# A change to a kernel

A Trainium2 kernel in raw Bass. Each change is traced through the code before it is run; then its result is given, and at the end why.

## The inputs

From the reference program:

~~~python
kernel_name = 'mk_xattn_seq_d2_seqx_r8_d05f78'
~~~

The reference program's inputs, by name, type and shape:

~~~text
x: float32 [16, 256, 160]
ctx_2048: float32 [16, 64, 256]
fside_S_0: float32 [256]
L0_xattn_W_q: float32 [160, 160]
L0_xattn_W_k: float32 [256, 160]
L0_xattn_W_v: float32 [256, 160]
L0_xattn_W_k_ip: float32 [256, 160]
L0_xattn_W_v_ip: float32 [256, 160]
L0_xattn_W_out: float32 [160, 160]
L0_xattn_b_out: float32 [160]
L1_xattn_Wq: float32 [160, 160]
L1_xattn_Wk: float32 [160, 256]
L1_xattn_Wv: float32 [160, 256]
L1_xattn_Wk_ip: float32 [160, 256]
L1_xattn_Wv_ip: float32 [160, 256]
L1_xattn_Wo: float32 [160, 160]
L1_xattn_bo: float32 [160]
~~~

## The kernel

This version passes the check below. Parts that the changes do not touch are left out, as marked.

~~~python
from contextlib import ExitStack
import numpy as np
import concourse.bass as bass
from concourse import mybir
F32 = mybir.dt.float32
BF16 = mybir.dt.bfloat16
ALU = mybir.AluOpType
ACT = mybir.ActivationFunctionType
AX_X = mybir.AxisListType.X
B, S, C, E, T = 16, 256, 160, 256, 64
H, D = 20, 8
N_IP = 4
PAIRS, R = H // 2, 2 * D
HC = C // 2
HP = PAIRS // 2
ROWS = B * S
NT = (T - N_IP, T)
# ... lines 18 to 23 left out
KR = 16 * len(Q_PARTS)
KM = KR + 4
V_COLS, NUM0, SUM0, QUAD0, VW_COLS = 16, 16, 24, 26, 32
KE = 2
IP_ROW = 32
Z1 = IP_ROW + H * N_IP
STEPS_UNROLLED = 4
N_G = 2 * B
C_ID, C_KHH, C_MV0, C_MV1, C_MHH0, C_MHH1, C_QSEL, C_MVH, C_ONE, C_END = np.cumsum(
    [0, 128, 2, 16, 16, 2, 2, VW_COLS, 2 * H, 128]).tolist()
def constants():
# ... lines 35 to 38 left out
    for layer, (mv, mhh) in enumerate(((C_MV0, C_MHH0), (C_MV1, C_MHH1))):
# ... lines 40 to 45 left out
    for half in range(2):
        for ch in range(HC):
            c[ch, C_MVH + half * H + (half * HC + ch) // D] = 1
    c[:, C_ONE:C_ONE + 128] = 1
    rows = np.zeros((2, 4, 128), np.float32)
    for layer in range(2):
        for part in range(2):
            for hh in range(2):
                rows[layer, 2 * part + hh, hh * NT[layer]:(hh + 1) * NT[layer]] = 1
    bf16 = mybir.dt.np(BF16)
    return c, rows.astype(bf16), np.eye(128).astype(bf16)
class At:
    def __init__(self, base, i=None):
        self.base, self.i = base, i
    def n(self, mul=1, add=0):
        v = self.base * mul + add
        return v if self.i is None else self.i * (STEPS_UNROLLED * mul) + v
    def block(self, mul=1, add=0):
        v = self.base // 2 * mul + add
        return v if self.i is None else self.i * (STEPS_UNROLLED // 2 * mul) + v
    def plus(self, k):
        return At(self.base + k, self.i)
    @property
    def layer(self):
        return self.base // B
def need(eng, sem, n):
    if not isinstance(n, int) or n > 0:
        eng.wait_ge(sem, n)
# ... lines 74 to 124 stand in the diff
            else:
                continue
            f = (w, t + d, k)
            order.append((t, f))
            plan[f] = bank, last.get(bank)
            last[bank] = f
    return order, plan
def xattn_kernel(nc, xT, ctxT, ctx0, ctx1, side, WQ, WK, WKIP, WV, WVIP, WO0, WREM, WOP, WO1, BO,
                 consts, ones_rows, ident16, outT):
    order, plan = bank_users()
    with ExitStack() as stack:
        def sb(name, shape, dt=F32):
            return stack.enter_context(nc.sbuf_tensor(name, shape, dt))
        def sem(name):
            return stack.enter_context(nc.semaphore(name))
        cst = sb("cst", [128, C_END])
        id16 = sb("id16", [128, 128], BF16)
        wq = [sb(f"wq{n}", [HC, 2, C]) for n in range(2)]
        wk = [sb(f"wk{n}", [128, KE, C]) for n in range(2)]
        wkip, wvip = sb("wkip", [128, KE, C]), sb("wvip", [128, KE, C])
        wv1 = sb("wv1", [128, KE, C])
        wo0 = sb("wo0", [128, C])
        wrem = sb("wrem", [Z1, C])
        wop = sb("wop", [HC, 2, C])
        wo1 = sb("wo1", [HC, 2, C])
# ... lines 150 to 153 left out
        kt = [sb(f"kt{n}", [HC, 2, B, T]) for n in range(2)]
# ... lines 155 to 158 left out
        qp = sb("qp", [HC, 3, 2, 2 * S], BF16)
        qr = sb("qr", [HC, 2 * S])
        kmk = sb("kmk", [HC, 2, 2, 128])
        kp = sb("kp", [HC, 3, 2, 2, 128], BF16)
        krem = sb("krem", [HC, 2, 2, 128])
# ... lines 164 to 167 left out
        mt = sb("mt", [4 * PAIRS, 2, S], BF16)
# ... lines 169 to 174 left out
        cw = sb("cw", [128, 2, KE, M2[0] + T + C])
        cw1 = sb("cw1", [128, 2, KE, M2[1]])
        vpb = sb("vpb", [HC, 2, 2, Z1])
        wz = sb("wz", [Z1, 2, C])
# ... lines 179 to 182 left out
        zt = sb("zt", [128, 2, S])
        e40 = sb("e40", [128, 8, 2 * H])
        e160 = sb("e160", [128, 3, 2 * H, N_IP])
        ps = stack.enter_context(nc.psum_tensor("ps", [128, 8, 512], F32))
        w_in, rest_in = sem("w_in"), sem("rest_in")
# ... lines 188 to 191 left out
        setup_ps, setup_sb, inv_step, simw_made = sem("setup_ps"), sem("setup_sb"), sem("inv_step"), sem("simw_made")
        q_ps, q_h, q_r, q_m, q_l = (sem(f"q_{n}") for n in ("ps", "h", "r", "m", "l"))
        k_mask, k_h, k_r, k_m, k_l = (sem(f"k_{n}") for n in ("mask", "h", "r", "m", "l"))
# ... lines 195 to 197 left out
        sc_ps, red_done, m_hi, m_lo, mt_ps, mt_sb = (
            sem(n) for n in ("sc_ps", "red_done", "m_hi", "m_lo", "mt_ps", "mt_sb"))
        st_ps, exp_done, u_ps, w_done, core_done = (sem(n) for n in ("st_ps", "exp_done", "u_ps", "w_done", "core_done"))
        vk_ps, v_made, sim_made, gram_made, simv_made = (
            sem(n) for n in ("vk_ps", "v_made", "sim_made", "gram_made", "simv_made"))
        vpb_made, vw_ps, wz_made = sem("vpb_made"), sem("vw_ps"), sem("wz_made")
        ot_sb, ot_ps, r_made, stat_made, z_made = (sem(n) for n in ("ot_sb", "ot_ps", "r_made", "stat_made", "z_made"))
# ... lines 205 to 207 left out
        pool_chain, act_chain = sem("pool_chain"), sem("act_chain")
        zt_ps, zt_sb, y_ps, y_sb, out_done = (sem(n) for n in ("zt_ps", "zt_sb", "y_ps", "y_sb", "out_done"))
        ident = cst[:, C_ID:C_ID + 128]
        def stats(lo, hi):
            return stat[:, :, :, lo:hi].rearrange("p t a c -> p (t a) c")
        def by_head(ap):
# ... lines 214 to 219 stand in the diff
                return q_r, a.n(1, 1)
            if what == "ot":
                return z_made, a.n(2, k + 1)
            if what == "sc":
                return red_done, a.n(6, 6 if k == 4 else k + 1)
            if what == "vk":
                return (gram_made if a.layer == 0 else v_made), a.n(1, 1)
            return {"mt": mt_sb, "zt": zt_sb, "vw": wz_made, "y": y_sb}[what], a.n(1, 1)
        def bank_of(what, a, k):
            return plan[what, a.base, k][0]
        def claim_bank(pe, what, a, k):
            if a.i is None:
                bank, before = plan[what, a.base, k]
                if before:
                    pe.wait_ge(*consumed(before, At(before[1])))
                return bank
            bank, before = plan[what, a.base + STEPS_UNROLLED, k]
            pe.wait_ge(*consumed(before, At(before[1] - STEPS_UNROLLED, a.i)))
            assert bank == plan[what, a.base, k][0]
            return bank
        def run(steps, stages, before_loop=None):
            def body(t):
                for what, d, k in stages_of(steps, t.base):
                    stages[what](t.plus(d), k)
            def program(eng):
                t = FIRST_STEP
                while t <= LAST_STEP:
                    if t in LOOPS:
                        if before_loop:
                            before_loop(t)
                        with eng.Fori(0, LOOPS[t]) as i:
                            for u in range(STEPS_UNROLLED):
                                body(At(t + u, i))
                        t += STEPS_UNROLLED * LOOPS[t]
                    else:
# ... lines 255 to 260 stand in the diff
            sp.dma_start(x[:, :, 0:2 * S], xT[:, :, 0:2 * S]).then_inc(x_in[0], 16)
            sp.dma_start(wq[0][:, :, :], WQ[0]).then_inc(w_in, 16)
            sp.dma_start(cst[:, :], consts).then_inc(w_in, 16)
            sp.dma_start(wvip[:, :, :], WVIP).then_inc(kv_in[1], 16)
            for n in range(2):
                for slot in range(2):
                    for b2 in range(2):
                        sp.dma_start(ks[n][KR:KM, slot, :, b2, :],
                                     ones_rows[n].unsqueeze(1).broadcast_to([4, PAIRS, 128])).then_inc(rows_in, 16)
            for n in range(2):
                sp.dma_start(cw[:, n, :, M2[0] + T:], WV[0]).then_inc(rest_in, 16)
            sp.dma_start(id16[:, :], ident16).then_inc(rest_in, 16)
            sp.dma_start(x[:, :, 2 * S:4 * S], xT[:, :, 2 * S:4 * S]).then_inc(x_in[1], 16)
            sp.dma_start(wk[1][:, :, :], WK[1]).then_inc(rest_in, 16)
            sp.dma_start(wop[:, :, :], WOP).then_inc(rest_in, 16)
            sp.dma_start(wrem[:, :], WREM).then_inc(rest_in, 16)
# ... lines 277 to 281 left out
            sp.dma_start(wv1[:, :, :], WV[1]).then_inc(rest_in, 16)
            sp.dma_start(x[:, :, 4 * S:], xT[:, :, 4 * S:]).then_inc(x_in[2], 16)
            def load_context(a, _):
                n = a.base % 2
                dst, src, first = ((cw[:, n, :, 0:M2[0] + T], ctx0, 0) if a.layer == 0
                                   else (cw1[:, n, :, :], ctx1, B))
                batch = fixed(sp, a.n(1, -first))
                need(sp, vk_ps, a.n(1, -1))
                sp.dma_start(dst, src[bass.ds(batch, 1)].rearrange("o p k t -> (o p) k t")).then_inc(cw_in[n], 16)
            def store(a, _):
                c = fixed(sp, a.n(S, -ROWS))
                sp.wait_ge(y_sb, a.n(1, 1))
                sp.dma_start(outT[:, :, bass.ds(c, S)], x[:, :, bass.ds(c, S)]).then_inc(out_done, 16)
            def stack_keys(a, _):
                sp.wait_ge(k_l, a.block(1, 1))
                slot = a.base // 2 % 2
                for j, part in enumerate(K_PARTS):
                    sp.dma_start(ks[a.layer][16 * j:16 * j + 16, slot, :, :, :], kp[:, part]).then_inc(k_stacked, 16)
            def stack_queries(a, _):
                sp.wait_ge(q_l, a.n(1, 1))
                slot = a.base // 2 % 2
                for j, part in enumerate(Q_PARTS):
                    sp.dma_start(qs[16 * j:16 * j + 16, slot, :, :], qp[:, part]).then_inc(q_stacked, 16)
            def stack_maxima(a, _):
                sp.wait_ge(mt_sb, a.n(1, 1))
                slot, b2 = a.base // 2 % 2, a.base % 2
                sp.dma_start(qs[KR:KM, slot, :, b2 * S:(b2 + 1) * S], mt[:, b2, :]).then_inc(m_stacked[b2], 16)
            run(SP_STEP, {"cwd": load_context, "outd": store, "kd": stack_keys, "qd": stack_queries,
                          "mtd": stack_maxima})(sp)
            sp.wait_ge(out_done, 16 * B)
        @block.tensor
        def _(pe):
            def accumulate(out, pairs_, sem_=None, **kw):
                for n, (l, r) in enumerate(pairs_):
                    last = nc.tensor.matmul(out, l, r, start=(n == 0), stop=(n == len(pairs_) - 1), **kw)
                if sem_ is not None:
                    last.then_inc(sem_, 1)
# ... lines 319 to 333 left out
            def setup(a, _):
# ... lines 335 to 337 left out
                pe.wait_ge(w_in, 32)
# ... lines 339 to 341 left out
            def keys1(a, _):
                pe.wait_ge(setup_sb, 8)
# ... lines 344 to 346 left out
            def q(a, _):
                half, lay = a.base % 2, a.layer
                if lay == 0:
                    if a.base == 0:
                        pe.wait_ge(w_in, 32)
                        pe.wait_ge(x_in[0], 16)
                    elif a.base == 2:
                        pe.wait_ge(x_in[1], 16)
                    elif a.base == 4:
                        pe.wait_ge(x_in[2], 16)
                else:
                    pe.wait_ge(y_sb, a.block(2, 2 - B))
                bank = claim_bank(pe, "q", a, 0)
                rows = bass.ds(a.block(2 * S, -lay * ROWS), 2 * S)
                accumulate(ps[0:HC, bank, :], [(wq[lay][:, h, half * HC:(half + 1) * HC], x[:, h, rows])
                                               for h in range(2)], q_ps)
            def sc(a, f):
                slot, b2 = a.base // 2 % 2, a.base % 2
                if f == 0:
                    pe.wait_ge(q_stacked, a.block(16 * len(Q_PARTS), 16 * len(Q_PARTS)))
                    pe.wait_ge(k_stacked, a.block(16 * len(K_PARTS), 16 * len(K_PARTS)))
                bank = claim_bank(pe, "sc", a, f)
                units = [(f // 2, 4 * (f % 2) + n) for n in range(4)] if f < 4 else [(n // 2, 8 + n % 2) for n in range(4)]
                for n, (tile, pair) in enumerate(units):
                    c = b2 * S + tile * 128
                    last = nc.tensor.matmul(ps[:, bank, n * 128:(n + 1) * 128], qs[0:KR, slot, pair, c:c + 128],
                                            ks[a.layer][0:KR, slot, pair, b2, :], start=True, stop=True)
                last.then_inc(sc_ps, 1)
            def mt_(a, _):
                pe.wait_ge(m_lo, a.n(1, 1))
                if a.base == 0:
                    pe.wait_ge(rest_in, 16 * 12)
                bank = claim_bank(pe, "mt", a, 0)
                for tile in range(2):
                    last = nc.tensor.matmul(ps[0:4 * PAIRS, bank, tile * 128:(tile + 1) * 128],
                                            mc[:, tile].rearrange("p a b c -> p (a b c)"), id16[:, :], start=True, stop=True)
                last.then_inc(mt_ps, 1)
            def st(a, c):
                slot, b2, m = a.base // 2 % 2, a.base % 2, M2[a.layer]
                if c == 0:
                    pe.wait_ge(m_stacked[b2], a.block(16, 16))
                    if a.base in (0, B):
                        pe.wait_ge(rows_in, 16 * 8)
                if a.base == 0 and c == 0:
                    pe.wait_ge(setup_sb, 12)
                need(pe, exp_done, a.n(5, c - 1))
                for n in range(2):
                    pair = 2 * c + n
                    last = nc.tensor.matmul(ps[0:m, 2 + (a.base + c) % 2, n * S:(n + 1) * S],
                                            ks[a.layer][0:KM, slot, pair, b2, 0:m],
                                            qs[0:KM, slot, pair, b2 * S:(b2 + 1) * S], start=True, stop=True)
                last.then_inc(st_ps, 1)
            def u(a, c):
# ... lines 400 to 402 left out
                need(pe, w_done, a.n(5, c - 1))
                nc.tensor.matmul(ps[0:M2[0], 4 + (a.base + c) % 2, :], gram[:, a.base % 2, :],
                                 pt[0:M2[0], a.base % 2, 2 * c:2 * c + 2, :].rearrange("p a b -> p (a b)"),
                                 start=True, stop=True).then_inc(u_ps, 1)
            def out_of(pair):
                j, grp = pair % 4, pair // 4
                return ps[32 * j:32 * j + VW_COLS, 6 + grp // 2, (grp % 2) * S:(grp % 2 + 1) * S]
            def group(grp):
                return range(4 * grp, min(4 * grp + 4, PAIRS))
            def pv(a, grp):
                if grp == 0:
                    need(pe, ot_sb, a.n(1, 0))
                    if a.base == 0:
                        pe.wait_ge(setup_sb, 12)
                    pe.wait_ge(v_made if a.layer else simv_made, a.n(1, 1))
# ... lines 418 to 423 stand in the diff
                                            pt[0:m, a.base % 2, pair, :], start=(grp != 1),
                                            stop=(a.layer == 1), skip_group_check=True)
                if grp == 2 and a.layer == 1:
                    last.then_inc(core_done, 1)
            def quad(a, grp):
                pe.wait_ge(w_done, a.n(5, (2, 4, 5)[grp]))
                for pair in group(grp):
                    last = nc.tensor.matmul(out_of(pair), cst[0:M2[0], C_QSEL:C_QSEL + VW_COLS],
                                            wt[:, a.base % 2, pair, :], start=False, stop=True, skip_group_check=True)
                if grp == 2:
                    last.then_inc(core_done, 1)
            def vk(a, _):
                n = a.base % 2
# ... lines 437 to 453 stand in the diff
                for grp in range(3):
                    p = 32 * len(group(grp))
                    last = nc.tensor.transpose(ps[:, bank, grp * 128:grp * 128 + p],
                                               ots[0:p, grp, tile * 128:(tile + 1) * 128], cst[0:p, C_ID:C_ID + p])
                last.then_inc(ot_ps, 1)
            def zt_(a, _):
                if a.layer == 0:
                    pe.wait_ge(ip_z, a.n(1, 1))
                pe.wait_ge(z_made, a.n(2, 2))
                bank = claim_bank(pe, "zt", a, 0)
                for tile in range(2):
                    for h, (lo, hi) in enumerate(((0, 128), (128, C + H * N_IP)) if a.layer == 0 else ((0, HC), (HC, C))):
                        last = nc.tensor.transpose(ps[0:hi - lo, bank, h * S + tile * 128:h * S + (tile + 1) * 128],
                                                   z[:, a.base % 2, tile, lo:hi], ident)
                last.then_inc(zt_ps, 1)
            def y(a, _):
                pe.wait_ge(zt_sb, a.n(1, 1))
                if a.layer == 0:
                    pe.wait_ge(wz_made, a.n(1, 1))
                bank = claim_bank(pe, "y", a, 0)
                for mh in range(2):
                    cols = slice(mh * HC, (mh + 1) * HC)
                    if a.layer == 0:
                        ops = [(wo0[:, cols], zt[:, 0, :]), (wz[:, a.base % 2, cols], zt[0:Z1, 1, :])]
                    else:
                        ops = [(wo1[:, h, cols], zt[0:HC, h, :]) for h in range(2)]
# ... lines 480 to 486 stand in the diff
        @block.scalar
        def _(act):
            nc.scalar.preload_act_table_set("natural_log_exp_and_others")
            for n in range(2):
                cols = slice(n * 8 * T, (n + 1) * 8 * T)
                act.dma_start(ca[:, :, cols], ctxT[:, :, cols]).then_inc(c_in[n], 16)
# ... lines 493 to 495 left out
            def keep_keys(layer, n, first):
                for half in range(2):
                    act.wait_ge(setup_ps, first + half)
                    nc.scalar.copy(kt[layer][:, half, 8 * n:8 * n + 8, 0:NT[layer]],
                                   ps[0:HC, 2 + 2 * half + n, :].rearrange("p (b t) -> p b t", t=T)[:, :, 0:NT[layer]]
                                   ).then_inc(setup_sb, 1)
            keep_keys(0, 0, 1)
            act.wait_ge(setup_ps, 4)
            for half in range(2):
                nc.scalar.copy(kt[0][:, half, :, T - N_IP:],
                               ps[0:HC, 6, half * 64:(half + 1) * 64].rearrange("p (b t) -> p b t", t=N_IP)).then_inc(setup_sb, 1)
            def setup(a, _):
                keep_keys(0, 1, 5)
                act.wait_ge(setup_ps, 9)
                nc.scalar.copy(vipt[:, :, :, :].rearrange("p h b t -> p (h b t)"), ps[0:HC, 7, 0:128]).then_inc(setup_sb, 1)
                nc.scalar.copy(inv[:, 0, :], ps[:, 7, 128:192]).then_inc(setup_sb, 1)
            def iplen(a, _):
# ... lines 513 to 516 left out
            def keys1(a, _):
                for n in range(2):
                    keep_keys(1, n, 10 + 2 * n)
            def otev(a, _):
# ... lines 521 to 523 left out
                nc.scalar.copy(ots[0:64, 2, :], ps[0:64, 7, 0:S]).then_inc(ot_sb, 1)
            def qh(a, _):
                half = a.base % 2
                act.wait_ge(q_ps, a.n(1, 1))
                need(act, q_stacked, a.block(16 * len(Q_PARTS), 0))
                nc.scalar.copy(qp[:, 0, half, :], ps[0:HC, bank_of("q", a, 0), :]).then_inc(q_h, 1)
            def qm(a, _):
                act.wait_ge(q_r, a.n(1, 1))
                nc.scalar.copy(qp[:, 1, a.base % 2, :], qr[:, :]).then_inc(q_m, 1)
            def kh(a, _):
                act.wait_ge(k_mask, a.block(1, 1))
                need(act, k_stacked, a.block(16 * len(K_PARTS), 0))
                nc.scalar.copy(kp[:, 0, :, :, :].rearrange("p a b c -> p (a b c)"), kmk[:, :, :, :].rearrange("p a b c -> p (a b c)")).then_inc(k_h, 1)
            def km(a, _):
                act.wait_ge(k_r, a.block(1, 1))
                nc.scalar.copy(kp[:, 1, :, :, :].rearrange("p a b c -> p (a b c)"), krem[:, :, :, :].rearrange("p a b c -> p (a b c)")).then_inc(k_m, 1)
            def exp(a, c):
                m = M2[a.layer]
                act.wait_ge(st_ps, a.n(5, c + 1))
                if c == 0:
                    need(act, core_done, a.n(1, -1))
                nc.scalar.activation(pt[0:m, a.base % 2, 2 * c:2 * c + 2, :].rearrange("p a b -> p (a b)"),
                                     ps[0:m, 2 + (a.base + c) % 2, :], ACT.Exp, scale=SCALE).then_inc(exp_done, 1)
            def rsq(a, _):
                act.wait_ge(ip_q2, a.n(1, 1))
                nc.scalar.activation(e40[:, 2, :], e40[:, 1, :], ACT.Ln).then_inc(act_chain, 1)
                act.wait_ge(act_chain, a.n(1, 2))
                nc.scalar.activation(e40[:, 3, :], e40[:, 2, :], ACT.Exp, scale=-0.5).then_inc(ip_rsq, 1)
            def ipe(a, _):
                act.wait_ge(ip_less, a.n(1, 1))
                nc.scalar.activation(e160[:, 2, :, :], e160[:, 1, :, :], ACT.Exp).then_inc(ip_exp, 1)
            def mtev(a, _):
                act.wait_ge(mt_ps, a.n(1, 1))
                need(act, m_stacked[a.base % 2], a.block(16, 0))
                nc.scalar.copy(mt[:, a.base % 2, :], ps[0:4 * PAIRS, bank_of("mt", a, 0), 0:S]).then_inc(mt_sb, 1)
            def ztev(a, _):
                act.wait_ge(zt_ps, a.n(1, 1))
                need(act, y_ps, a.n(1, 0))
                bank = bank_of("zt", a, 0)
                if a.layer == 0:
                    nc.scalar.copy(zt[:, 0, :], ps[:, bank, 0:S])
                    nc.scalar.copy(zt[0:Z1, 1, :], ps[0:Z1, bank, S:2 * S]).then_inc(zt_sb, 1)
                else:
                    nc.scalar.copy(zt[0:HC, :, :], ps[0:HC, bank, :].rearrange("p (a b) -> p a b", a=2)).then_inc(zt_sb, 1)
            run(ACT_STEP, {"otev": otev, "qh": qh, "qm": qm, "kh": kh, "km": km, "exp": exp, "rsq": rsq, "ipe": ipe,
                           "mtev": mtev, "ztev": ztev, "setup": setup, "iplen": iplen, "keys1": keys1})(act)
        @block.vector
        def _(dve):
            for n in range(2):
                nc.vector.memset(vb[n][:, :, :, :], 0.0).then_inc(zeroed, 1)
            nc.vector.memset(vpb[:, :, :, 0:IP_ROW], 0.0).then_inc(zeroed, 1)
            dve.wait_ge(c_in[0], 32)
            dve.wait_ge(c_in[1], 16)
            ipc = ca[:, :, :].rearrange("p k (b t) -> p k b t", t=T)[:, :, :, T - N_IP:]
            for e in range(KE):
                last = nc.vector.tensor_tensor(ipsq[:, e, :].rearrange("p (b t) -> p b t", t=N_IP), ipc[:, e], ipc[:, e], ALU.mult)
            last.then_inc(sq_made, 1)
            dve.wait_ge(w_in, 32)
            dve.wait_ge(zeroed, 3)
            for n, col in ((0, C_MHH0), (1, C_MHH1)):
                for ring in range(2):
                    nc.vector.tensor_copy(vb[n][:, ring, :, SUM0:SUM0 + 2],
                                          cst[0:M2[n], col:col + 2].unsqueeze(1).broadcast_to([M2[n], PAIRS, 2])).then_inc(vsum, 1)
            def qr_(a, _):
                half = a.base % 2
                dve.wait_ge(q_h, a.n(1, 1))
                need(dve, q_l, a.n(1, 0))
                nc.vector.tensor_tensor(qr[:, :], ps[0:HC, bank_of("q", a, 0), :], qp[:, 0, half, :],
                                        ALU.subtract).then_inc(q_r, 1)
            def w(a, c):
# ... lines 594 to 597 left out
                nc.vector.tensor_tensor(wt[:, r, 2 * c:2 * c + 2, :].rearrange("p a b -> p (a b)"),
                                        ps[0:M2[0], 4 + (a.base + c) % 2, :],
                                        pt[0:M2[0], r, 2 * c:2 * c + 2, :].rearrange("p a b -> p (a b)"),
                                        ALU.mult).then_inc(w_done, 1)
            def on(a, tile):
                dve.wait_ge(ot_ps, a.n(2, tile + 1))
                o = ps[:, bank_of("ot", a, tile), 0:PAIRS * VW_COLS].rearrange("p (a c) -> p a c", c=VW_COLS)
# ... lines 605 to 612 left out
                nc.vector.tensor_tensor(z[:, a.base % 2, tile, 0:C].rearrange("p (a b c) -> p a b c", b=2, c=D),
                                        o[:, :, 0:R].rearrange("p a (b c) -> p a b c", c=D),
                                        rs[:, tile, :, :].unsqueeze(3).broadcast_to([128, PAIRS, 2, D]),
                                        ALU.mult).then_inc(z_made, 1)
            def red(a, f):
                nt = NT[a.layer]
# ... lines 619 to 629 left out
            def neg(a, _):
# ... lines 631 to 633 left out
                nc.vector.tensor_scalar(mc[:, :, 0, :, :], src, -1.0, None, ALU.mult).then_inc(m_hi, 1)
                dve.wait_ge(m_hi, a.n(1, 1))
                for tile in range(2):
                    last = nc.vector.scalar_tensor_tensor(mc[:, tile, 1, :, :], src[:, tile], -1.0, mc[:, tile, 0, :, :],
                                                          ALU.mult, ALU.subtract)
                last.then_inc(m_lo, 1)
            def ipa(a, _):
                dve.wait_ge(stat_made, a.n(2, 2))
                need(dve, ip_fused, a.n(1, 0))
                nc.vector.scalar_tensor_tensor(by_head(e40[:, 0, :]), stats(8, 10), EPS2, stats(8, 10),
                                               ALU.mult, ALU.mult).then_inc(ip_least, 1)
# ... lines 645 to 648 left out
                nc.vector.tensor_scalar(e40[:, 0, :], e40[:, 1, :], -0.5, None, ALU.mult).then_inc(ip_half, 1)
            def ipm(a, _):
                dve.wait_ge(ip_fused, a.n(1, 1))
                nc.vector.tensor_reduce(e40[:, 7, :], e160[:, 0, :, :], AX_X, ALU.max).then_inc(ip_max, 1)
            def ipr(a, _):
                dve.wait_ge(ip_exp, a.n(1, 1))
                nc.vector.tensor_reduce(e40[:, 5, :], e160[:, 2, :, :], AX_X, ALU.add).then_inc(ip_sum, 1)
                dve.wait_ge(ip_sum, a.n(1, 1))
                nc.vector.reciprocal(e40[:, 6, :], e40[:, 5, :]).then_inc(ip_rec, 1)
            def vprep(a, _):
# ... lines 659 to 665 stand in the diff
                                        ALU.mult).then_inc(v_made, 1)
                if lay:
                    return
                if a.base == 0:
                    dve.wait_ge(simw_made, 1)
                need(dve, simv_made, a.n(1, 0))
                nc.vector.tensor_tensor(sim8[:, :, :], o[:, NT[0]:T].unsqueeze(1).broadcast_to([m, 2, N_IP]),
                                        simw[:, bass.ds(a.n(), 1), :, :].rearrange("p o h n -> p (o h) n"),
                                        ALU.mult).then_inc(sim_made, 1)
                nc.vector.tensor_tensor(gram[:, r, :].rearrange("p (h t) -> p h t", h=2),
                                        o[:, 0:NT[0]].unsqueeze(1).broadcast_to([m, 2, NT[0]]),
                                        cst[0:m, C_MHH0:C_MHH0 + 2].unsqueeze(2).broadcast_to([m, 2, NT[0]]),
                                        ALU.mult).then_inc(gram_made, 1)
                dve.wait_ge(sim_made, a.n(1, 1))
                nc.vector.tensor_copy(vb[0][:, r, :, NUM0:NUM0 + 8],
                                      sim8[:, :, :].rearrange("p a b -> p (a b)").unsqueeze(1).broadcast_to([m, PAIRS, 8])
                                      ).then_inc(simv_made, 1)
# ... lines 683 to 689 stand in the diff
                bank = bank_of("y", a, 0)
                rows = bass.ds(a.n(S, -a.layer * ROWS), S)
                for mh in range(2):
# ... lines 693 to 699 stand in the diff
            tt = nc.gpsimd.tensor_tensor
            def iplen(a, _):
                pool.wait_ge(setup_sb, 8)
                nc.gpsimd.tensor_scalar(inv[:, 0, :], inv[:, 0, :], EPS2, None, ALU.max).then_inc(inv_step, 1)
                pool.wait_ge(inv_step, 2)
                tt(inv[:, 2, :], inv[:, 1, :], inv[:, 1, :], ALU.mult).then_inc(inv_step, 1)
                pool.wait_ge(inv_step, 3)
                tt(inv[:, 2, :], inv[:, 2, :], inv[:, 0, :], ALU.mult).then_inc(inv_step, 1)
                pool.wait_ge(inv_step, 4)
                nc.gpsimd.tensor_scalar(inv[:, 2, :], inv[:, 2, :], -0.5 * SEM_SCALE, 1.5 * SEM_SCALE,
                                        ALU.mult, ALU.add).then_inc(inv_step, 1)
                pool.wait_ge(inv_step, 5)
                tt(inv[:, 3, :], inv[:, 2, :], inv[:, 1, :], ALU.mult).then_inc(inv_step, 1)
                pool.wait_ge(inv_step, 6)
                pool.wait_ge(w_in, 32)
                for hh in range(2):
# ... lines 716 to 755 stand in the diff
            IPC = 7
            def ipb(a, _):
                pool.wait_ge(ip_half, a.n(1, 1))
                pool.wait_ge(ip_rsq, a.n(1, 1))
                r, r2, r15 = e40[:, 3, :], e40[:, 4, :], e40[:, 2, :]
                raw = ipraw[:, a.base % 4, :, :, :].rearrange("p t a (h n) -> p (t a h) n", n=N_IP)
                ins = tt(r2, r, r, ALU.mult)
                nc.gpsimd.tensor_scalar(r15, r, 1.5, None, ALU.mult)
                nc.gpsimd.tensor_scalar(e160[:, 1, :, :], raw, SCALE, None, ALU.mult)
                linked(a, IPC, 1, ins)
                linked(a, IPC, 2, tt(r2, r2, e40[:, 0, :], ALU.mult))
                linked(a, IPC, 3, tt(r2, r2, r, ALU.mult))
                linked(a, IPC, 4, tt(r2, r2, r15, ALU.add))
                linked(a, IPC, 5, tt(e160[:, 0, :, :].rearrange("p (a h) n -> p a h n", h=2),
                                     stats(0, 8).rearrange("p a (h n) -> p a h n", h=2),
                                     by_head(r2).unsqueeze(3).broadcast_to([128, 2 * PAIRS, 2, N_IP]), ALU.mult))
                tt(e160[:, 0, :, :], e160[:, 0, :, :], e160[:, 1, :, :], ALU.add).then_inc(ip_fused, 1)
            def ipd(a, _):
                pool.wait_ge(ip_max, a.n(1, 1))
                tt(e160[:, 1, :, :], e160[:, 0, :, :], e40[:, 7, :].unsqueeze(2).broadcast_to([128, 2 * H, N_IP]),
                   ALU.subtract).then_inc(ip_less, 1)
            def ipz(a, _):
# ... lines 778 to 781 left out
                linked(a, IPC, 6, tt(share, share, fside[:, :].unsqueeze(2).broadcast_to([128, 2, H]), ALU.mult))
                need(pool, zt_ps, a.n(1, -1))
                for tile in range(2):
                    ins = tt(z[:, a.base % 2, tile, C:].rearrange("p (a n) -> p a n", n=N_IP), e160[:, 2, tile * H:(tile + 1) * H, :],
                             e40[:, 6, tile * H:(tile + 1) * H].unsqueeze(2).broadcast_to([128, H, N_IP]), ALU.mult)
# ... lines 787 to 790 left out
            def vpb_(a, _):
                if a.base == 0:
                    pool.wait_ge(zeroed, 3)
                need(pool, vw_ps, a.n(1, -1))
                for half in range(2):
                    last = tt(vpb[:, a.base % 2, half, IP_ROW:].rearrange("p (h n) -> p h n", n=N_IP),
                              vipt[:, half, bass.ds(a.n(), 1), :].broadcast_to([HC, H, N_IP]),
# ... lines 798 to 804 stand in the diff
           L1_xattn_Wo, L1_xattn_bo):
    import concourse.bacc as bacc
    from concourse.bass_utils import run_bass_kernel_spmd
    def tiles(w, p):
        w = np.asarray(w)
        return w.reshape(-1, p, w.shape[1]).transpose(1, 0, 2)
    perm = np.arange(C).reshape(HP, 2, R).transpose(1, 2, 0).ravel()
    wq0, wq1 = np.asarray(L0_xattn_W_q)[:, perm], np.asarray(L1_xattn_Wq).T[:, perm]
    wk0, wk1 = np.asarray(L0_xattn_W_k)[:, perm], np.asarray(L1_xattn_Wk).T[:, perm]
    ctx = np.asarray(ctx_2048).transpose(0, 2, 1).reshape(B, KE, 128, T).transpose(0, 2, 1, 3)
    text = ctx[..., :NT[0]]
    wo = np.asarray(L0_xattn_W_out)
    wrem = np.zeros((Z1, C), np.float32)
    wrem[:C - 128] = wo[128:]
    consts, ones_rows, ident16 = constants()
    data = {
        "xT": np.asarray(x).reshape(ROWS, 2, HC).transpose(2, 1, 0),
        "ctxT": ctx.transpose(1, 2, 0, 3).reshape(128, KE, B * T),
        "ctx0": np.concatenate([text, text, ctx], axis=3),
        "ctx1": np.concatenate([ctx, ctx], axis=3),
        "side": np.asarray(fside_S_0).reshape(2, 128).T,
# ... lines 826 to 828 left out
        "WV": np.stack([tiles(L0_xattn_W_v, 128), tiles(np.asarray(L1_xattn_Wv).T, 128)]),
# ... lines 830 to 849 left out
~~~

## The check

Each version is built for the chip and then run in the instruction-level simulator with its race detector on. The run must end, and the outputs must be finite and agree with the reference within bounds. A version can fail by a data race, a semaphore race, a deadlock, NaN or inf, wrong values, a read of memory that it has not written, or a refusal by the build. The simulator fills memory that was never written with NaN and refuses most reads of bytes that still belong to an earlier tile. The race detector takes semaphore waits and drains, with what follows from them, as order. Queue order serves between TensorE's matmuls and transposes, except in the row-tile case below; on another engine it does not order a compute instruction's write after an earlier compute instruction's read, whatever the distance. It also counts as data races, when nothing orders them, two engines on one PSUM bank and 32-partition quadrant, reads included; two matmuls from different row tiles of one tiling mode into one bank and quadrant; and two Pool instructions in which different Q7 cores both read or both write the same 16 partitions, the cores being counted from each operand's start partition. A wait on an engine's compute instruction covers its earlier compute instructions. Most reads of SBUF or PSUM bytes last written under another tensor's name are refused, padding included.

## Change 1, to the kernel above

~~~diff
--- before.py
+++ after.py
@@ -74,51 +74,64 @@
 def fixed(eng, v):
     return v if isinstance(v, int) else eng.snap(v)
 PE_STEP = [
-    [("st", 0, 0), ("st", 0, 1), ("y", -2, 0), ("u", 0, 0), ("st", 0, 2), ("q", 3, 0), ("setup", 3, 0), ("u", 0, 1),
-     ("sc", 1, 0), ("st", 0, 3), ("sc", 1, 1), ("u", 0, 2), ("pv", 0, 0), ("sc", 1, 2), ("st", 0, 4), ("quad", 0, 0),
-     ("sc", 1, 3), ("u", 0, 3), ("sc", 1, 4), ("ot", -1, 0), ("u", 0, 4), ("pv", 0, 1), ("ot", -1, 1), ("keys1", 1, 0),
-     ("vk", 1, 0), ("vw", -1, 0), ("mt", 1, 0), ("quad", 0, 1), ("zt", -1, 0), ("pv", 0, 2), ("quad", 0, 2)],
-    [("st", 0, 0), ("st", 0, 1), ("sc", 1, 0), ("sc", 1, 1), ("ot", -1, 0), ("ot", -1, 1), ("st", 0, 2), ("sc", 1, 2),
-     ("sc", 1, 3), ("st", 0, 3), ("vk", 1, 0), ("q", 3, 0), ("st", 0, 4), ("sc", 1, 4), ("pv", 0, 0), ("mt", 1, 0),
-     ("y", -2, 0), ("vw", -1, 0), ("pv", 0, 1), ("zt", -1, 0), ("pv", 0, 2)]]
+    [("sc", 1, 0), ("sc", 1, 1), ("sc", 1, 2), ("sc", 1, 3), ("sc", 1, 4), ("mt", 1, 0), ("q", 3, 0), ("vk", 1, 0),
+     ("setup", 2, 0), ("keys1", 2, 0)],
+    [("st", 0, 0), ("st", 0, 1), ("q", 3, 0), ("ot", -1, 0), ("u", 0, 0), ("st", 0, 2), ("vk", 1, 0),
+     ("ot", -1, 1), ("u", 0, 1), ("sc", 1, 0), ("st", 0, 3), ("u", 0, 2), ("sc", 1, 1), ("pv", 0, 0), ("st", 0, 4),
+     ("zt", -2, 0), ("vw", -1, 0), ("u", 0, 3), ("sc", 1, 2), ("quad", 0, 0), ("sc", 1, 3), ("u", 0, 4),
+     ("sc", 1, 4), ("pv", 0, 1), ("y", -2, 0), ("mt", 1, 0), ("quad", 0, 1), ("pv", 0, 2), ("quad", 0, 2)],
+    [("st", 0, 0), ("st", 0, 1), ("sc", 1, 0), ("sc", 1, 1), ("st", 0, 2), ("q", 3, 0), ("sc", 1, 2), ("sc", 1, 3),
+     ("ot", -1, 0), ("st", 0, 3), ("ot", -1, 1), ("pv", 0, 0), ("zt", -2, 0), ("sc", 1, 4), ("st", 0, 4),
+     ("vk", 1, 0), ("pv", 0, 1), ("mt", 1, 0), ("vw", -1, 0), ("y", -2, 0), ("pv", 0, 2)]]
 ACT_STEP = [
-    [("exp", 0, 0), ("exp", 0, 1), ("qh", 3, 0), ("kh", 3, 0), ("exp", 0, 2), ("qm", 3, 0), ("exp", 0, 3), ("km", 3, 0),
-     ("setup", 3, 0), ("iplen", 2, 0), ("exp", 0, 4), ("rsq", -1, 0), ("keys1", 1, 0), ("ipe", -1, 0), ("mtev", 1, 0),
-     ("ztev", -1, 0), ("otev", 0, 0)],
-    [("exp", 0, 0), ("exp", 0, 1), ("rsq", -1, 0), ("ipe", -1, 0), ("exp", 0, 2), ("kh", 3, 0), ("exp", 0, 3), ("qh", 3, 0),
-     ("exp", 0, 4), ("qm", 3, 0), ("km", 3, 0), ("mtev", 1, 0), ("ztev", -1, 0), ("otev", 0, 0)]]
+    [("mtev", 1, 0), ("kh", 3, 0), ("km", 3, 0), ("qh", 3, 0), ("qm", 3, 0), ("setup", 2, 0), ("iplen", 2, 0),
+     ("keys1", 2, 0)],
+    [("exp", 0, 0), ("exp", 0, 1), ("ipe", -2, 0), ("qh", 3, 0), ("exp", 0, 2), ("qm", 3, 0), ("exp", 0, 3),
+     ("kh", 3, 0), ("exp", 0, 4), ("ztev", -2, 0), ("rsq", -1, 0), ("km", 3, 0), ("mtev", 1, 0), ("otev", 0, 0)],
+    [("exp", 0, 0), ("exp", 0, 1), ("ipe", -2, 0), ("exp", 0, 2), ("qh", 3, 0), ("exp", 0, 3), ("qm", 3, 0),
+     ("exp", 0, 4), ("ztev", -2, 0), ("kh", 3, 0), ("km", 3, 0), ("mtev", 1, 0), ("rsq", -1, 0), ("otev", 0, 0)]]
 DVE_STEP = [
-    [("ysb", -2, 0), ("w", 0, 0), ("qr", 3, 0), ("w", 0, 1), ("red", 1, 0), ("red", 1, 1), ("w", 0, 2), ("red", 1, 2),
-     ("red", 1, 3), ("w", 0, 3), ("red", 1, 4), ("neg", 1, 0), ("on", -1, 0), ("w", 0, 4), ("on", -1, 1), ("vprep", 1, 0),
-     ("ipa", -1, 0), ("wz", -1, 0), ("ipm", -1, 0), ("ipr", -1, 0)],
-    [("red", 1, 0), ("red", 1, 1), ("on", -1, 0), ("on", -1, 1), ("ipa", -1, 0), ("red", 1, 2), ("red", 1, 3),
-     ("ipm", -1, 0), ("vprep", 1, 0), ("qr", 3, 0), ("red", 1, 4), ("neg", 1, 0), ("ipr", -1, 0), ("ysb", -2, 0), ("wz", -1, 0)]]
+    [("red", 1, 0), ("red", 1, 1), ("red", 1, 2), ("red", 1, 3), ("red", 1, 4), ("neg", 1, 0), ("kr", 3, 0),
+     ("kl", 3, 0), ("qr", 3, 0), ("ql", 3, 0), ("kmask", 4, 0), ("vprep", 1, 0)],
+    [("ipm", -2, 0), ("on", -1, 0), ("qr", 3, 0), ("w", 0, 0), ("on", -1, 1), ("ipr", -2, 0), ("vprep", 1, 0),
+     ("w", 0, 1), ("red", 1, 0), ("ipa", -1, 0), ("w", 0, 2), ("red", 1, 1), ("wz", -1, 0), ("red", 1, 2),
+     ("w", 0, 3), ("red", 1, 3), ("w", 0, 4), ("red", 1, 4), ("neg", 1, 0), ("ysb", -2, 0)],
+    [("ipm", -2, 0), ("red", 1, 0), ("red", 1, 1), ("ipr", -2, 0), ("qr", 3, 0), ("red", 1, 2), ("red", 1, 3),
+     ("on", -1, 0), ("on", -1, 1), ("ipa", -1, 0), ("red", 1, 4), ("neg", 1, 0), ("vprep", 1, 0), ("wz", -1, 0),
+     ("ysb", -2, 0)]]
 POOL_STEP = [
-    [("ql", 3, 0), ("kr", 3, 0), ("kl", 3, 0), ("iplen", 2, 0), ("vpb", -1, 0), ("ipb", -1, 0), ("ipd", -1, 0),
-     ("ipz", -1, 0), ("kmask", 4, 0)],
-    [("ipb", -1, 0), ("ipd", -1, 0), ("kr", 3, 0), ("vpb", -1, 0), ("ipz", -1, 0), ("ql", 3, 0), ("kl", 3, 0), ("kmask", 4, 0)]]
-SP_STEP = [[("cwd", 2, 0), ("qd", 3, 0), ("mtd", 1, 0), ("kd", 3, 0), ("outd", -2, 0)],
-           [("cwd", 2, 0), ("outd", -2, 0), ("mtd", 1, 0), ("qd", 3, 0), ("kd", 3, 0)]]
+    [("iplen", 2, 0)],
+    [("ipd", -2, 0), ("ipz", -2, 0), ("ql", 3, 0), ("kr", 3, 0), ("ipb", -1, 0), ("vpb", 0, 0), ("kl", 3, 0),
+     ("kmask", 4, 0)],
+    [("ipd", -2, 0), ("ipz", -2, 0), ("ql", 3, 0), ("kr", 3, 0), ("ipb", -1, 0), ("vpb", 0, 0), ("kl", 3, 0),
+     ("kmask", 4, 0)]]
+SP_STEP = [
+    [("cwd", 2, 0), ("qd", 3, 0), ("mtd", 1, 0), ("kd", 3, 0)],
+    [("qd", 3, 0), ("cwd", 2, 0), ("mtd", 1, 0), ("kd", 3, 0), ("outd", -2, 0)],
+    [("qd", 3, 0), ("cwd", 2, 0), ("mtd", 1, 0), ("kd", 3, 0), ("outd", -2, 0)]]
 FILLS = ("q", "ot", "sc", "vk", "mt", "zt", "vw", "y")
+SMALL_FILLS, SMALL0 = ("vk", "vw"), 256
 SHARED_BANKS = ((0, 1), (0, 1, 4, 5))
 LAYER0_ONLY = ("u", "quad", "vw", "w", "wz", "rsq", "ipe", "ipr", "ipa", "ipb", "ipm", "ipd", "vpb", "ipz")
 LAYER1_ONLY = ("outd",)
 BY_BLOCK = ("kh", "km", "kmask", "kr", "kl", "kd")
 ONCE = ("setup", "iplen", "keys1")
 FIRST_STEP, LAST_STEP = -4, N_G + 1
-LOOPS = {3: 2, B + 2: 2}
+LOOPS = {4: 2, B + 2: 2}
 def present(what, g):
     if not 0 <= g < N_G or (what in BY_BLOCK and g % 2) or (what == "qd" and g % 2 == 0) or (what in ONCE and g):
         return False
     return not ((what in LAYER0_ONLY and g >= B) or (what in LAYER1_ONLY and g < B))
 def stages_of(steps, t):
-    return [(w, d, k) for w, d, k in steps[t >= B] if present(w, t + d)]
+    return [(w, d, k) for w, d, k in steps[0 if t < 0 else 1 if t < B else 2] if present(w, t + d)]
 def bank_users():
     order, plan, last, turn = [], {}, {}, 0
     for t in range(FIRST_STEP, LAST_STEP + 1):
         banks = SHARED_BANKS[t >= B]
         for w, d, k in stages_of(PE_STEP, t):
-            if w in FILLS:
+            if w in SMALL_FILLS or (w, k) == ("pv", 2):
+                bank = 7
+            elif w in FILLS:
                 bank, turn = banks[turn % len(banks)], turn + 1
             elif w == "u":
                 bank = 4 + (t + d + k) % 2
@@ -214,6 +227,8 @@
             return ap.rearrange("p (a h) -> p a h", h=2)
         def consumed(f, a):
             what, k = f[0], f[2]
+            if what == "pv":
+                return ot_sb, a.n(1, 1)
             if what == "u":
                 return w_done, a.n(5, k + 1)
             if what == "q":
@@ -255,6 +270,42 @@
                         body(At(t))
                         t += 1
             return program
+        def splits(eng, tt):
+            def kmask(a, _):
+                lay, nt = a.layer, NT[a.layer]
+                if a.base == 0:
+                    eng.wait_ge(w_in, 32)
+                    eng.wait_ge(setup_sb, 4)
+                elif a.base == 2:
+                    eng.wait_ge(setup_sb, 6)
+                elif a.base == B:
+                    eng.wait_ge(setup_sb, 12)
+                need(eng, k_l, a.block(1, 0))
+                bs = bass.ds(a.n(1, -lay * B), 2)
+                mask = cst[0:HC, C_KHH:C_KHH + 2].unsqueeze(1).unsqueeze(3)
+                for half in range(2):
+                    out = kmk[:, half, :, :]
+                    last = tt(out[:, :, 0:2 * nt].rearrange("p b (h t) -> p b h t", h=2),
+                              kt[lay][:, half, bs, 0:nt].unsqueeze(2).broadcast_to([HC, 2, 2, nt]),
+                              mask.broadcast_to([HC, 2, 2, nt]), ALU.mult)
+                    if lay == 0:
+                        last = tt(out[:, :, 2 * nt:].rearrange("p b (h t) -> p b h t", h=2),
+                                  kt[0][:, half, bs, nt:T].unsqueeze(2).broadcast_to([HC, 2, 2, N_IP]),
+                                  mask.broadcast_to([HC, 2, 2, N_IP]), ALU.mult)
+                last.then_inc(k_mask, 1)
+            def flat(ap):
+                return ap.rearrange("p a b c -> p (a b c)")
+            def kr(a, _):
+                eng.wait_ge(k_h, a.block(1, 1))
+                tt(flat(krem[:, :, :, :]), flat(kmk[:, :, :, :]), flat(kp[:, 0, :, :, :]), ALU.subtract).then_inc(k_r, 1)
+            def kl(a, _):
+                eng.wait_ge(k_m, a.block(1, 1))
+                tt(flat(kp[:, 2, :, :, :]), flat(krem[:, :, :, :]), flat(kp[:, 1, :, :, :]), ALU.subtract).then_inc(k_l, 1)
+            def ql(a, _):
+                half = a.base % 2
+                eng.wait_ge(q_m, a.n(1, 1))
+                tt(qp[:, 2, half, :], qr[:, :], qp[:, 1, half, :], ALU.subtract).then_inc(q_l, 1)
+            return {"kmask": kmask, "kr": kr, "kl": kl, "ql": ql}
         block = stack.enter_context(nc.Block())
         @block.sync
         def _(sp):
@@ -418,6 +469,8 @@
                     if a.base in (0, B):
                         pe.wait_ge(vsum, 4)
                 pe.wait_ge(exp_done, a.n(5, (2, 4, 5)[grp]))
+                if grp == 2:
+                    claim_bank(pe, "pv", a, grp)
                 m = M2[a.layer]
                 for pair in group(grp):
                     last = nc.tensor.matmul(out_of(pair), vb[a.layer][:, a.base % 2, pair, :],
@@ -437,17 +490,19 @@
                 pe.wait_ge(cw_in[n], a.block(16, 16))
                 if a.base in (0, B):
                     pe.wait_ge(rest_in, 16 * 12)
+                if a.base == 0:
+                    pe.wait_ge(setup_sb, 8)
                 bank = claim_bank(pe, "vk", a, 0)
                 m = M2[a.layer]
                 if a.layer == 0:
-                    accumulate(ps[0:m, bank, 0:T + C], [(cw[:, n, e, 0:m], cw[:, n, e, m:m + T + C])
+                    accumulate(ps[0:m, bank, SMALL0:SMALL0 + T + C], [(cw[:, n, e, 0:m], cw[:, n, e, m:m + T + C])
                                                         for e in range(KE)], vk_ps)
                 else:
-                    accumulate(ps[0:m, bank, 0:C], [(cw1[:, n, e, :], wv1[:, e, :]) for e in range(KE)], vk_ps)
+                    accumulate(ps[0:m, bank, SMALL0:SMALL0 + C], [(cw1[:, n, e, :], wv1[:, e, :]) for e in range(KE)], vk_ps)
             def vw(a, _):
                 pe.wait_ge(vpb_made, a.n(1, 1))
                 bank = claim_bank(pe, "vw", a, 0)
-                accumulate(ps[0:Z1, bank, 0:C], [(vpb[:, a.base % 2, h, :], wop[:, h, :]) for h in range(2)], vw_ps)
+                accumulate(ps[0:Z1, bank, SMALL0:SMALL0 + C], [(vpb[:, a.base % 2, h, :], wop[:, h, :]) for h in range(2)], vw_ps)
             def ot(a, tile):
                 pe.wait_ge(ot_sb, a.n(1, 1))
                 bank = claim_bank(pe, "ot", a, tile)
@@ -480,7 +535,7 @@
                     accumulate(ps[0:HC, bank, mh * S:(mh + 1) * S], ops, y_ps if mh else None)
             def settle(t):
                 last = {plan[f][0]: f for step, f in order if step < t}
-                for bank in SHARED_BANKS[t >= B]:
+                for bank in SHARED_BANKS[t >= B] + (7,):
                     pe.wait_ge(*consumed(last[bank], At(last[bank][1])))
             run(PE_STEP, {"q": q, "sc": sc, "mt": mt_, "st": st, "u": u, "pv": pv, "quad": quad, "vk": vk, "vw": vw,
                           "ot": ot, "zt": zt_, "y": y, "setup": setup, "keys1": keys1}, settle)(pe)
@@ -659,7 +714,7 @@
                 m, r, lay = M2[a.layer], a.base % 2, a.layer
                 dve.wait_ge(vk_ps, a.n(1, 1))
                 need(dve, core_done, a.n(1, -1))
-                o = ps[0:m, bank_of("vk", a, 0), :]
+                o = ps[0:m, bank_of("vk", a, 0), SMALL0:]
                 mv, v0 = (C_MV1, 0) if lay else (C_MV0, T)
                 nc.vector.tensor_tensor(vb[lay][:, r, :, 0:R], o[:, v0:v0 + C].rearrange("p (a c) -> p a c", c=R),
                                         cst[0:m, mv:mv + R].unsqueeze(1).broadcast_to([m, PAIRS, R]),
@@ -683,7 +738,7 @@
             def wz_(a, _):
                 dve.wait_ge(vw_ps, a.n(1, 1))
                 need(dve, y_ps, a.n(1, -1))
-                nc.vector.tensor_tensor(wz[:, a.base % 2, :], ps[0:Z1, bank_of("vw", a, 0), 0:C], wrem[:, :],
+                nc.vector.tensor_tensor(wz[:, a.base % 2, :], ps[0:Z1, bank_of("vw", a, 0), SMALL0:SMALL0 + C], wrem[:, :],
                                         ALU.add).then_inc(wz_made, 1)
             def ysb(a, _):
                 dve.wait_ge(y_ps, a.n(1, 1))
@@ -693,7 +748,7 @@
                     last = nc.vector.scalar_tensor_tensor(x[:, mh, rows], ps[0:HC, bank, mh * S:(mh + 1) * S],
                                                           bo[:, a.layer, mh:mh + 1], x[:, mh, rows], ALU.add, ALU.add)
                 last.then_inc(y_sb, 1)
-            run(DVE_STEP, {"qr": qr_, "w": w, "on": on, "red": red, "neg": neg, "ipa": ipa, "ipm": ipm, "ipr": ipr, "vprep": vprep,
+            run(DVE_STEP, {**splits(dve, nc.vector.tensor_tensor), "qr": qr_, "w": w, "on": on, "red": red, "neg": neg, "ipa": ipa, "ipm": ipm, "ipr": ipr, "vprep": vprep,
                            "wz": wz_, "ysb": ysb})(dve)
         @block.gpsimd
         def _(pool):
@@ -716,40 +771,6 @@
                     last = nc.gpsimd.tensor_scalar(simw[:, :, hh, :], inv[0:M2[0], 3, :].rearrange("p (b n) -> p b n", n=N_IP),
                                                    cst[0:M2[0], C_MHH0 + hh:C_MHH0 + hh + 1], None, ALU.mult)
                 last.then_inc(simw_made, 1)
-            def kmask(a, _):
-                lay, nt = a.layer, NT[a.layer]
-                if a.base == 0:
-                    pool.wait_ge(w_in, 32)
-                    pool.wait_ge(setup_sb, 4)
-                elif a.base == 2:
-                    pool.wait_ge(setup_sb, 6)
-                elif a.base == B:
-                    pool.wait_ge(setup_sb, 12)
-                need(pool, k_l, a.block(1, 0))
-                bs = bass.ds(a.n(1, -lay * B), 2)
-                mask = cst[0:HC, C_KHH:C_KHH + 2].unsqueeze(1).unsqueeze(3)
-                for half in range(2):
-                    out = kmk[:, half, :, :]
-                    last = tt(out[:, :, 0:2 * nt].rearrange("p b (h t) -> p b h t", h=2),
-                              kt[lay][:, half, bs, 0:nt].unsqueeze(2).broadcast_to([HC, 2, 2, nt]),
-                              mask.broadcast_to([HC, 2, 2, nt]), ALU.mult)
-                    if lay == 0:
-                        last = tt(out[:, :, 2 * nt:].rearrange("p b (h t) -> p b h t", h=2),
-                                  kt[0][:, half, bs, nt:T].unsqueeze(2).broadcast_to([HC, 2, 2, N_IP]),
-                                  mask.broadcast_to([HC, 2, 2, N_IP]), ALU.mult)
-                last.then_inc(k_mask, 1)
-            def flat(ap):
-                return ap.rearrange("p a b c -> p (a b c)")
-            def kr(a, _):
-                pool.wait_ge(k_h, a.block(1, 1))
-                tt(flat(krem[:, :, :, :]), flat(kmk[:, :, :, :]), flat(kp[:, 0, :, :, :]), ALU.subtract).then_inc(k_r, 1)
-            def kl(a, _):
-                pool.wait_ge(k_m, a.block(1, 1))
-                tt(flat(kp[:, 2, :, :, :]), flat(krem[:, :, :, :]), flat(kp[:, 1, :, :, :]), ALU.subtract).then_inc(k_l, 1)
-            def ql(a, _):
-                half = a.base % 2
-                pool.wait_ge(q_m, a.n(1, 1))
-                tt(qp[:, 2, half, :], qr[:, :], qp[:, 1, half, :], ALU.subtract).then_inc(q_l, 1)
             def linked(a, per, k, ins):
                 ins.then_inc(pool_chain, 1)
                 pool.wait_ge(pool_chain, a.n(per, k))
@@ -798,7 +819,7 @@
                               cst[0:HC, C_MVH + half * H:C_MVH + (half + 1) * H].unsqueeze(2).broadcast_to([HC, H, N_IP]),
                               ALU.mult)
                 last.then_inc(vpb_made, 1)
-            run(POOL_STEP, {"kmask": kmask, "kr": kr, "kl": kl, "ql": ql, "ipb": ipb, "ipd": ipd,
+            run(POOL_STEP, {**splits(pool, tt), "ipb": ipb, "ipd": ipd,
                             "ipz": ipz, "vpb": vpb_, "iplen": iplen})(pool)
 def kernel(x, ctx_2048, fside_S_0, L0_xattn_W_q, L0_xattn_W_k, L0_xattn_W_v, L0_xattn_W_k_ip, L0_xattn_W_v_ip,
            L0_xattn_W_out, L0_xattn_b_out, L1_xattn_Wq, L1_xattn_Wk, L1_xattn_Wv, L1_xattn_Wk_ip, L1_xattn_Wv_ip,
~~~

### Trace

1. The diff, hunk by hunk.
- Step tables: three phases (t<0, t<B, rest), new orders. `zt`, `ztev`, `ipm`, `ipd`, `ipe`, `ipr`, `ipz` move to offset -2, `vpb` to 0, PE/ACT `setup` and `keys1` to 2. For t<0, `kr`, `kl`, `ql`, `kmask` run on DVE. `LOOPS` now starts at 4.
- `bank_users`: `vk`, `vw` and `("pv", 2)` take PSUM bank 7.
- `consumed`: `pv` is released by `ot_sb`.
- `splits`: the four stages, parameterised by engine; `k_mask`, `k_r`, `k_l`, `q_l` now have two incrementing engines.
- `pv`: claim at `grp == 2`.
- `vk`: waits `setup_sb` 8 at g=0; output at columns 256 on. `vw` likewise.
- `settle`: adds bank 7.
- `vprep`, `wz_`: read from column 256. DVE and Pool `run` take `splits`; Pool's copies are removed.

2. Shapes. `vk` layer 0 writes 256:480 (T+C=224), the others 256:416; `pv` group 2 writes `ps[.., 7, 0:256]`. All fit in 512 columns. `vprep` reads up to `v0 + C` = 224 of 256. DVE `tensor_tensor` on the `splits` operands has both inputs in SBUF from partition 0, at most three free dims: legal.

3. Bank 7 written-bits. The Trainium skill, PSUM, states that a first matmul clears the bits of the whole bank on the quadrants it writes. Does `vk` or `vw` fall between `pv` 2 (start) and `quad` 2 (accumulate)? Both end the phase-1 list, adjacent, so no. Phase 2 has no `quad`. Group 0/1 in bank 6 keeps the order pv0, quad0, pv1 (`start=False`), quad1.

4. Bank 7 claims. Phase 1, step t: vk(t+1), vw(t-1), pv2(t). vk waits `ot_sb` ≥ t (otev(t-1) done); vw waits `gram_made` ≥ t+2, the last PSUM read of `vprep`; pv2 waits `wz_made` ≥ t. `otev` follows `core_done` in lines left out. At t=0 `vw(-1)` is absent and pv2(0) claims from vk(1). vk(0) at t=-1 has no predecessor and waits `setup_sb` 8: copies 1-2 (`keep_keys`), 3-4, 5-6, then 7-8 from bank 7. That closes it. t=16: vk(17), vw(15), pv2(16); vw waits `v_made` ≥ 18, and DVE lists `vprep` before `wz`: no cycle.

5. Loop bank assertion. Fills per phase-1 step: q, 2 ot, 5 sc, zt, y, mt = 11; four steps give 44, even over two banks. The claim in the loop takes predecessors of the plan at base+4; steps 3 to 11 are all steady, g up to 15 (`kmask` at 11+4) stays in layer 0. Phase 2: 11 fills, 44 divisible by 4. First loop step 18 borrows step 22's predecessor minus 4, lying in step 17 or 18; step 17 has the same fill list. Step 25+4 = 29 for `kmask` is present by parity alike. The assertion holds.

6. Which engine runs what. DVE: `kmask` g=0 (t=-4), g=2 (t=-2); `kr`, `kl` g=0 (t=-3), g=2 (t=-1); `ql` g=0,1,2. Pool from t=0: `ql(3)`, `kmask(4)` at t=0; `kr(4)`, `kl(4)` at t=1. Handover: Pool `kmask(4)` waits `k_l` ≥ 2, DVE's `kl(2)`; `ql(3)` waits `q_m` ≥ 4, after `q_r` 4, after DVE `qr(3)`, which needs `q_l` ≥ 3. Each Pool increment follows the last DVE one, so the counts are unambiguous.

7. Prologue deadlock? t=-3: PE q(0); ACT kh(0), km(0), qh(0), qm(0); DVE kr(0), kl(0), qr(0), ql(0): a chain. t=-2: PE q(1), setup, keys1; ACT qh(1), qm(1), setup, iplen, keys1; DVE qr(1), ql(1), then `kmask(2)` on `setup_sb` 6, given by ACT `setup` after qm(1). Pool `iplen` waits 8. PE `keys1` waits 8. t=-1: ACT mtev(0), kh(2); DVE red, neg, kr(2); PE sc(0), mt(0), q(2), vk(0). SP: cwd(1), qd absent (g=2 even), mtd(0), kd(2). No cycle found.

8. `kmask(2)` overwrites `kmk`, read by `kr(0)` on the same engine: `need(k_l, 1)` waits on `kl(0)`, covering `kr(0)`. `qh(2)` waits `q_stacked` for block 0; `kh(2)` waits `k_stacked`. Closed.

9. Stacking slots. `kd(g)` at step g-3 writes `ks` slot `g // 2 % 2`, last read by st(g-3) in that same step. It needs a path from those reads. `kd(4)` at t=1 waits `k_l` ≥ 3: kl(4) after km(4), which in phase 1 follows `exp(0,4)` on ACT, which waits `st_ps` for st(1,4). Covered; phase 2 has `km` after exp 4 too. `qd(5)` at t=2 overwrites `qs` slot 0, read by st(1): qh(5) follows exp(2,0) on ACT. Covered. `mtd(t+1)` follows mtev, after exp 4 of step t.

10. Moved ip chain, steady state. Step t: ipm(t-2), ipd, ipe, ipr, ipz(t-2), then ipa(t-1), rsq, ipb(t-1). `linked` counts: ipb links 1-5, ipz 6 (7 left out); ipz(g-1) precedes ipb(g) on Pool, so order holds. ipb(g) writes `e160[:,1]`, read by ipe(g-1): the wait on `ip_rsq` covers it, as rsq follows ipe on ACT. `e160[:,0]` was read by ipd(g-1) on Pool, covered by link 6. ipe(g) writes `e160[:,2]`, read by ipz(g-1) on Pool: ipe waits `ip_less` from ipd(g), later on Pool. ipr(g) likewise through `ip_exp`. ipm(g) writes `e40[:,7]` after `ip_fused`, later than ipd(g-1).

11. `stat` has no ring: `stats` indexes `stat[:, :, :, lo:hi]`. ipb(g) reads `stats(0, 8)` in step g+1; `on(g+1)` rewrites it in step g+2. In phase 1 DVE runs ipm(g), waiting `ip_fused` ≥ g+1, before `on(g+1)`; phase 2 also opens with `ipm`. Covered. ipa's `need(ip_fused, a.n(1,0))` guards `e40[:,0:2]`.

12. `z` ring. `on(g)` writes `z[g%2]` in step g+1, last read by zt(g-2) in step g. Its own waits are left out. By path: `on(g)` waits `ot_ps` of ot(g), later on PE than zt(g-2). ipz has `need(zt_ps, -1)`. ztev waits `y_ps` of g-1. Closed.

13. `vpb(g)` at step g needs `vw_ps` ≥ g-1, from vw(g-2) at step g-1; it reads `vipt` of ACT `setup`. vpb(0) prints only `zeroed`, but Pool `iplen` waited `setup_sb` 8 earlier. wz(g) needs `y_ps` ≥ g-1, y(g-2) in step g. Deadlock at ACT ztev/rsq? Pool ipb(t-1) waits rsq, after ztev(t-2), needing zt(t-2), needing ipz(t-2), earlier on Pool. ACT kh(t+3) precedes; km waits kr, before ipb on Pool. DVE wz(t-1) waits vw, needing vpb from step t-1. No cycle.

14. Layer 1 queries. q(16) at t=13 waits `y_sb` ≥ 2; q(30) at t=27 needs 16; q(16+2j) needs y(2j+1), made at step 2j+3, long before. `cwd(t+2)` needs `vk_ps` ≥ t+1, from step t-1.

15. `keys1` at t=-2 and banks 2-5: PE waits 8; st(0,0) waits `setup_sb` 12. Banks 4/5 `u` come later. The bodies of PE `setup` and `keys1` are left out. Bank 6: pv(0) waits 12. Phase change: sc at t=16 on banks 4/5 claims from `u` through `w_done`.

16. No printed line leaves an access unordered, and no cycle or failed assertion was found. The riskiest new access is `vk`/`vw` sharing bank 7 with `pv` group 2 and `otev`, closed by `claim_bank(pe, "pv", a, grp)` and `return ot_sb, a.n(1, 1)`. A race through omitted lines remains possible; the forecast is a pass.

Verdict before the run: it passes the check (chance of passing: 62 in 100).

### Result

The version passed the check.

## Why change 1 passed

A near version failed with a data race:

~~~text
PsumBankConflict: PSUM bank conflict (core 0): Activation READ(ps) and the earlier PE WRITE(ps) both use PSUM bank 7, partitions 0-31, and nothing orders them: the earlier instruction is PE instruction #116 and engine Activation is only synchronized with PE instructions through #109.
Prior Instruction I-664 :  PE Matmult wait:S[w_done]>=5 out=[dt.float32@ps_set+3584:[[4096, 32], [1, 256]]] in=[dt.float32@wt_set+2048:[[5120, 120], [1, 256]], dt.float32@cst_set+166:[[366, 120], [1, 32]]] start_tensor_calc=False stop_tensor_calc=True tile_size=(128, 32) tile_position=(0, 0) 
[cut]
~~~

From that version to this one (the hunks that bear on the fault; one other is left out):

~~~diff
--- before.py
+++ after.py
@@ -111,5 +111,5 @@
     [("qd", 3, 0), ("cwd", 2, 0), ("mtd", 1, 0), ("kd", 3, 0), ("outd", -2, 0)]]
 FILLS = ("q", "ot", "sc", "vk", "mt", "zt", "vw", "y")
-SMALL_FILLS, SMALL0 = ("vk", "vw", "mt"), 256
+SMALL_FILLS, SMALL0 = ("vk", "vw"), 256
 SHARED_BANKS = ((0, 1), (0, 1, 4, 5))
 LAYER0_ONLY = ("u", "quad", "vw", "w", "wz", "rsq", "ipe", "ipr", "ipa", "ipb", "ipm", "ipd", "vpb", "ipz")
@@ -130,5 +130,5 @@
         banks = SHARED_BANKS[t >= B]
         for w, d, k in stages_of(PE_STEP, t):
-            if w in SMALL_FILLS:
+            if w in SMALL_FILLS or (w, k) == ("pv", 2):
                 bank = 7
             elif w in FILLS:
@@ -228,4 +228,6 @@
         def consumed(f, a):
             what, k = f[0], f[2]
+            if what == "pv":
+                return ot_sb, a.n(1, 1)
             if what == "u":
                 return w_done, a.n(5, k + 1)
@@ -428,5 +430,5 @@
                 bank = claim_bank(pe, "mt", a, 0)
                 for tile in range(2):
-                    last = nc.tensor.matmul(ps[0:4 * PAIRS, bank, SMALL0 + tile * 128:SMALL0 + (tile + 1) * 128],
+                    last = nc.tensor.matmul(ps[0:4 * PAIRS, bank, tile * 128:(tile + 1) * 128],
                                             mc[:, tile].rearrange("p a b c -> p (a b c)"), id16[:, :], start=True, stop=True)
                 last.then_inc(mt_ps, 1)
@@ -468,4 +470,6 @@
                         pe.wait_ge(vsum, 4)
                 pe.wait_ge(exp_done, a.n(5, (2, 4, 5)[grp]))
+                if grp == 2:
+                    claim_bank(pe, "pv", a, grp)
                 m = M2[a.layer]
                 for pair in group(grp):
@@ -605,5 +611,5 @@
                 act.wait_ge(mt_ps, a.n(1, 1))
                 need(act, m_stacked[a.base % 2], a.block(16, 0))
-                nc.scalar.copy(mt[:, a.base % 2, :], ps[0:4 * PAIRS, bank_of("mt", a, 0), SMALL0:]).then_inc(mt_sb, 1)
+                nc.scalar.copy(mt[:, a.base % 2, :], ps[0:4 * PAIRS, bank_of("mt", a, 0), 0:S]).then_inc(mt_sb, 1)
             def ztev(a, _):
                 act.wait_ge(zt_ps, a.n(1, 1))
~~~

The tightest place is bank 7, now shared by `vk`, `vw` and group 2 of `pv`/`quad`. The rule, from the check and the Trainium skill, PSUM, is that two engines on one bank and quadrant collide even at different columns, so `SMALL0` alone protects nothing.

The near version put `mt` in bank 7, and `pv` group 2 claimed nothing. I-664 writes `ps_set+3584` (7 × 512) from `wt` and `cst_set+166` (`C_QSEL`) after `w_done>=5`: `quad` group 2 of g=0. The ScalarE read is likely `mtev`, which is ordered with TensorE by `mt_ps` only. After `mt` come 4 `quad` matmuls, 2 `pv` matmuls, then this one: 109 + 7 = 116, matching the message.

The passing version returns `mt` to banks 0/1 (0, 1, 4, 5 from step 16) and enters `("pv", 2)` in the plan. `claim_bank(pe, "pv", a, grp)` holds group 2 until the reader of the previous fill is done (VectorE's `wz_made`, or `gram_made`/`v_made` where `vw` is absent; at t=31, where `vk` is absent too, ScalarE's `ot_sb`). `return ot_sb, a.n(1, 1)` holds the next `vk` until `otev` is done. `quad` follows `pv` 2 in TensorE queue order. In the original kernel the same `quad` was safe because no rotating fill used bank 7. On the chip: not run.

The trace in hindsight. The forecast was right. Step 4 decided it, following the bank 7 claim chain, whose `pv` link the near version lacked; step 5's counts (11 fills, 44) recount correctly.

Two details are false. Step 4, "vw waits `gram_made` ≥ t+2": at t=15 the predecessor is vk(16), layer 1, so the wait is `v_made` ≥ 17. Step 5, "29 for `kmask` is present": `present` drops odd g for `BY_BLOCK` stages, so it is absent. The same rule drops step 5's `kmask` at 11+4 = 15, so the largest g there is 14; the conclusion that layer 0 is not left still holds.

Left-out lines carried step 4 (`otev` after `core_done`), step 10 (link 7), step 11 (the shape and writer of `stat`) and step 15. The pass settles step 16's doubt about omitted lines for the simulator only.

To carry over. When a change packs another output into spare columns of a PSUM bank, list every writer and reader of that bank and quadrant, including those outside the claim plan. Check that each TensorE write waits for the other engine's previous read, whatever the columns.
